# A change to a kernel

A Trainium2 kernel in raw Bass. Each change is traced through the code before it is run; then its result is given, and at the end why.

## The inputs

From the reference program:

~~~python
kernel_name = 'mk_decoder_preln_d1_seqx_r4_e86fe8'
~~~

The reference program's inputs, by name, type and shape:

~~~text
x: float32 [16, 256, 512]
fside_S2_0: float32 [256]
ctx_2048: float32 [16, 256, 512]
L0_attn_w_qkv: float32 [1536, 512]
L0_attn_w_proj: float32 [512, 512]
L0_xattn_k: float32 [32, 512]
L0_ffn_gate_w: float32 [512, 1536]
L0_ffn_up_w: float32 [512, 1536]
L0_ffn_down_w: float32 [1536, 512]
L0_ffn_gate_scale: float32 [1536]
L0_ffn_up_scale: float32 [1536]
L0_ffn_down_scale: float32 [512]
~~~

## The kernel

This version passes the check below. Parts that the changes do not touch are left out, as marked.

~~~python
import itertools
from contextlib import ExitStack
import concourse.bass as bass
from concourse import mybir
F32 = mybir.dt.float32
F16 = mybir.dt.float16
BF16 = mybir.dt.bfloat16
I32 = mybir.dt.int32
ALU = mybir.AluOpType
ACT = mybir.ActivationFunctionType
AXIS = mybir.AxisListType
P = 128
RMAX = bass.bass_isa.ReduceOp.max
EPS = 1e-5
ROUND = 1.5 * 2.0 ** 23
MASKED = -1e30
FP8_STEP = 1.5 * 2.0 ** 20
FP8_MIN_NORMAL = 2.0 ** -6
LAGS = (1, 2, 3, 4, 5)
HIGH_ON_ACT, LOW_ON_DVE = (1, 3, 5, 7), (4,)
class Step:
    def __init__(self, sem):
        self.sem, self.value = sem, 0
class Program:
    def __init__(self, nc, ctx):
        self.nc, self.ctx, self.steps = nc, ctx, {}
        self.queues = {e: [] for e in ("sync", "scalar", "vector", "gpsimd", "tensor")}
    def step(self, name):
        if name not in self.steps:
            self.steps[name] = Step(self.ctx.enter_context(self.nc.semaphore(name)))
        return self.steps[name]
    def put(self, engine, build, after=(), done=None, by=1):
        step = self.step(done) if done else None
        self.queues[engine].append((list(after), build, step, by))
        if step is None:
            return None
        step.value += by
        return (step, step.value)
    def load(self, queue, out, in_, after=(), done=None):
        eng = {"sync": self.nc.sync, "scalar": self.nc.scalar, "gpsimd": self.nc.gpsimd}[queue]
        return self.put(queue, lambda: eng.dma_start(out, in_), after, done, 16)
    def emit(self, block):
        for engine, queue in self.queues.items():
# ... lines 44 to 58 left out
            {"sync": block.sync, "scalar": block.scalar, "vector": block.vector,
             "gpsimd": block.gpsimd, "tensor": block.tensor}[engine](run)
class Ring:
    def __init__(self, tiles):
        self.tiles, self.free, self.at = tiles, [[] for _ in tiles], 0
        self.taken = set()
    def take(self):
        i = self.at % len(self.tiles)
        self.at += 1
        assert i not in self.taken, "a tile is released before it is taken again"
        self.taken.add(i)
        waits, self.free[i] = self.free[i], []
        return i, self.tiles[i], waits
    def release(self, i, *tokens):
        self.taken.discard(i)
        self.free[i] += [t for t in tokens if t is not None]
def decoder_kernel(nc, x, skip, ctx_in, w_qkv, w_proj, k_turned, w_gate, w_up, w_down,
                   gate_scale, up_scale, down_scale, x1_dram, wq8_dram, out, parts=3):
    V, S, G, T = nc.vector, nc.scalar, nc.gpsimd, nc.tensor
    B, N, C = x.shape
    HEADS, D = 16, C // 16
    CB = C // P
    NT = N // P
    M_HEADS, M_POS = k_turned.shape[0], N // k_turned.shape[0]
    INNER = w_gate.shape[1]
    IB = INNER // P
    SCORE_SCALE = float(D) ** -0.5
    with ExitStack() as ctx:
        prog = Program(nc, ctx)
        put, load = prog.put, prog.load
        def sb(where, name, shape, dt):
            return where.enter_context(nc.sbuf_tensor(name, shape, dt))
        def pb(where, name, shape, dt):
            return where.enter_context(nc.psum_tensor(name, shape, dt))
        ident = sb(ctx, "ident", [P, P], F32)
        ident_b = sb(ctx, "ident_b", [P, P], BF16)
        ident_h = sb(ctx, "ident_h", [P, P], F16)
        ones = sb(ctx, "ones", [P, P], F32)
        minus_half = sb(ctx, "minus_half", [P, 4], F32)
        PIECE = 512
        wmax = sb(ctx, "wmax", [P, 2, CB * INNER // PIECE], F32)
        z = put("gpsimd", lambda: G.memset(ident[:], 0.0), done="const")
        put("gpsimd", lambda: G.memset(ones[:], 1.0), done="const")
        put("gpsimd", lambda: G.memset(minus_half[:], -0.5), done="const")
        z = put("gpsimd", lambda: G.affine_select(
            out=ident[:], in_=ident[:], compare_op=ALU.not_equal, fill=1.0, base=0,
            pattern=[[-1, P]], channel_multiplier=1), [z], "const")
        put("gpsimd", lambda: G.tensor_copy(ident_b[:], ident[:]), [z], "const")
        const_ready = put("gpsimd", lambda: G.tensor_copy(ident_h[:], ident[:]), [z], "const")
        misc = Ring([pb(ctx, f"misc{i}", [P, 512], F32) for i in range(2)])
        cols = sb(ctx, "cols", [P, 2 * IB + M_HEADS], F32)
        gs, us, skips = cols[:, 0:IB], cols[:, IB:2 * IB], cols[:, 2 * IB:]
# ... lines 111 to 114 left out
        r1 = load("scalar", rows_s[0:IB, :], gate_scale.rearrange("(b p) -> b p", p=P), [], "rows_in")
        r1 = load("scalar", rows_s[IB:2 * IB, :], up_scale.rearrange("(b p) -> b p", p=P), [], "rows_in")
        r1 = load("scalar", rows_k[:], skip.rearrange("(h i) -> h i", i=M_POS), [], "rows_in")
        z = put("gpsimd", lambda: G.memset(same_seq[:], 1.0), done="const")
        z = put("gpsimd", lambda: G.affine_select(
            out=same_seq[:], in_=same_seq[:], compare_op=ALU.is_ge, fill=0.0, base=0,
            pattern=[[-M_POS, B], [0, M_POS]], channel_multiplier=1), [z], "const")
        same_ready = put("gpsimd", lambda: G.affine_select(
            out=same_seq[:], in_=same_seq[:], compare_op=ALU.is_ge, fill=0.0, base=M_POS - 1,
            pattern=[[M_POS, B], [0, M_POS]], channel_multiplier=-1), [z], "const")
        final = []
        HALVES = 2
        H_HEADS = HEADS // HALVES
        part1 = ctx.enter_context(ExitStack())
        q = lambda *a: sb(part1, *a)
        misc.tiles.append(pb(part1, "misc2", [P, 512], F32))
        misc.free.append([])
        mask_n1 = q("mask_n1", [P, 2, N], BF16)
        mask_kq = q("mask_kq", [P, 4, P], BF16)
        pick = q("pick", [P, H_HEADS, P], BF16)
        wqkvT = q("wqkvT", [P, CB, 3 * C], BF16)
        wprojT = q("wprojT", [P, CB, C], BF16)
        ws = q("ws", [P, 8], F32)
        z = put("gpsimd", lambda: G.memset(mask_n1[:], 0.0), done="const")
        put("gpsimd", lambda: G.affine_select(
            out=mask_n1[:], in_=mask_n1[:], compare_op=ALU.is_ge, fill=MASKED, base=P,
            pattern=[[0, 2], [-1, N]], channel_multiplier=1), [z], "const")
        z = put("gpsimd", lambda: G.memset(mask_kq[:], 0.0), done="const")
        put("gpsimd", lambda: G.affine_select(
            out=mask_kq[:], in_=mask_kq[:], compare_op=ALU.is_ge, fill=MASKED, base=0,
            pattern=[[0, 4], [1, P]], channel_multiplier=-1), [z], "const")
        z = put("gpsimd", lambda: G.memset(pick[:], 1.0), done="const")
        z = put("gpsimd", lambda: G.affine_select(
            out=pick[:], in_=pick[:], compare_op=ALU.is_ge, fill=0.0, base=0,
            pattern=[[-3, H_HEADS], [0, P]], channel_multiplier=1), [z], "const")
        part1_const = put("gpsimd", lambda: G.affine_select(
            out=pick[:], in_=pick[:], compare_op=ALU.is_ge, fill=0.0, base=2,
            pattern=[[3, H_HEADS], [0, P]], channel_multiplier=-1), [z], "const")
        PAIRS = HEADS // 2
        X_TILES, LOAD_AHEAD = 7, 3
        x_ring = Ring([q(f"x_sb{i}", [P, NT, C], F32) for i in range(X_TILES)])
        stats = q("stats", [P, NT, 6], F32)
        small = [q(f"small{i}", [P, 24], F32) for i in range(3)]
        xn = q("xn", [P, NT, C], F32)
        xq = q("xq", [P, NT, C], BF16)
        xqT = Ring([q(f"xqT{i}", [P, CB, N], BF16) for i in range(2)])
        diag = q("diag", [P, NT, P], F32)
        cbc = Ring([q(f"cbc{i}", [P, N], F32) for i in range(2)])
        state = {}
        hold = {"s1": [], "s0": [], "st0": [], "st1": [], "pv": [], "xn": [], "xq": [], "diag": [], "rest": [],
                "mparts": [], "o_sb": [], "oq": [], "oqT": [], "osmall0": [], "osmall1": [], "stats": [], "sm0": [], "sm1": [], "sm2": []}
        def normalise(b):
            st = state[b] = {}
            xi, xs, fr = x_ring.take()
            st["x"] = (xi, xs)
            view = x[b].rearrange("(t p) c -> p t c", p=P)
            got = st["x_in"] = load("sync", xs[:], view, fr, f"x_in{xi}")
            for _ in range(LOAD_AHEAD):
                yield
            sm = small[b % 3]
            key = f"sm{b % 3}"
            mean, var = sm[:, 0:2 * NT:2], sm[:, 1:2 * NT:2]
            rstd, shift, am, inv, c = (sm[:, 4 + 2 * j:6 + 2 * j] for j in range(5))
            for t in range(NT):
                a = put("vector", lambda t=t: V.bn_stats(stats[:, t, :], xs[:, t, :]), [got] + hold["stats"], "ln")
                a = put("vector", lambda t=t: V.bn_aggr(sm[:, 2 * t:2 * t + 2], stats[:, t, :]), [a] + hold[key], "ln")
            hold["stats"] = [a]
            a = put("vector", lambda: V.tensor_scalar(rstd, var, EPS, None, ALU.add), [a], "ln")
            yield
            r = put("gpsimd", lambda: G.tensor_tensor(rstd, rstd, minus_half[:, 0:NT], ALU.pow), [a, const_ready], "rstd")
            yield
            a = put("vector", lambda: V.scalar_tensor_tensor(out=shift, in0=mean, scalar=-1.0, in1=rstd,
                                                             op0=ALU.mult, op1=ALU.mult), [r], "ln")
            yield
            for t in range(NT):
                n = put("scalar", lambda t=t: S.activation(
                    xn[:, t, :], xs[:, t, :], ACT.Identity, bias=shift[:, t:t + 1], scale=rstd[:, t:t + 1]),
                    [a] + hold["xn"], "xn")
            st["ln_done"] = n
            yield
            a = put("vector", lambda: V.tensor_reduce(out=am, in_=xn[:], op=ALU.max, axis=AXIS.X,
                                                      apply_absolute_value=True), [n], "ln")
            a = put("vector", lambda: V.tensor_scalar(am, am, EPS, None, ALU.max), [a], "ln")
            a = put("vector", lambda: V.reciprocal(inv, am), [a], "ln")
            a = put("vector", lambda: V.tensor_scalar(inv, inv, 127.0, None, ALU.mult), [a], "ln")
            a = put("vector", lambda: V.tensor_scalar(c, am, 1.0 / 127.0, None, ALU.mult), [a], "ln")
            st["c"], st["c_ready"] = c, a
            yield
            for t in range(NT):
                n = put("scalar", lambda t=t: S.activation(
                    xn[:, t, :], xn[:, t, :], ACT.Copy, bias=ROUND, scale=inv[:, t:t + 1]), [a, n], "xround")
            for t in range(NT):
                dg = put("gpsimd", lambda t=t: G.tensor_scalar(diag[:, t, :], ident[:], c[:, t:t + 1], 0.0, ALU.mult, ALU.add),
                         [a] + hold["diag"], "diag")
            hold[key] = [n]
            yield
            qz = put("vector", lambda: V.tensor_scalar(xq[:], xn[:], ROUND, None, ALU.subtract), [n] + hold["xq"], "xq")
            hold["xn"] = [qz]
            yield
            mi, bank, fr = misc.take()
            for t in range(NT):
                tr = put("tensor", lambda t=t, bank=bank: T.matmul(
                    bank[:, t * P:(t + 1) * P], ones[:], diag[:, t, :], start=True, stop=True),
                    [dg] + fr, "cbc_pe" if t == NT - 1 else None)
            hold["diag"] = [tr]
            ci, cc, fr = cbc.take()
            e = put("scalar", lambda cc=cc, bank=bank: S.activation(cc[:], bank[:, 0:N], ACT.Copy), [tr] + fr, "cbc")
            misc.release(mi, e)
            st["cbc"] = (ci, cc, e)
            yield
            mi, bank, fr = misc.take()
            bb = bank[:].bitcast(BF16).rearrange("p (c n) -> p c n", c=CB)
            for cb in range(CB):
                for t in range(NT):
                    last = cb == CB - 1 and t == NT - 1
                    tr = put("tensor", lambda cb=cb, t=t, bb=bb: T.transpose(
                        bb[:, cb, t * P:(t + 1) * P], xq[:, t, cb * P:(cb + 1) * P], ident_b[:]),
                        [qz, const_ready] + fr, "xqT_pe" if last else None)
            hold["xq"] = [tr]
            ti, tt, fr = xqT.take()
            yield
            e = put("scalar", lambda tt=tt, bb=bb: S.activation(tt[:], bb, ACT.Copy), [tr] + fr, "xqT")
            misc.release(mi, e)
            st["xqT"] = (ti, tt, e)
            yield
        def drain(gen):
            for _ in gen:
                pass
        WB = 4
        with ExitStack() as prep:
# ... lines 245 to 251 left out
            def advance(gen, steps):
                for _ in range(steps):
                    next(gen, None)
            def magnitude(i):
                return put("vector", lambda: V.tensor_reduce(
                    out=sums[:, i:i + 1], in_=raws[i][:], op=ALU.add, axis=AXIS.XY,
                    apply_absolute_value=True), [got[i]], "wsum")
            def total(pieces, at, ready):
                n = len(pieces)
                mi, bank, fr = misc.take()
                tot = put("tensor", lambda: T.matmul(bank[:, 0:n], ones[:], sums[:, pieces[0]:pieces[0] + n],
                                                     start=True, stop=True), [ready, const_ready] + fr, "wtot")
                t = put("vector", lambda: V.tensor_reduce(out=ws[:, at:at + 1], in_=bank[:, 0:n], op=ALU.add,
                                                          axis=AXIS.X), [tot], "ws")
                misc.release(mi, t)
                t = put("vector", lambda: V.tensor_scalar(ws[:, at:at + 1], ws[:, at:at + 1], 1.0 / (n * C * C), EPS,
                                                          ALU.mult, ALU.max), [t], "ws")
                return put("vector", lambda: V.reciprocal(ws[:, at + 1:at + 2], ws[:, at:at + 1]), [t], "ws")
            def rounded(i, inv, ready):
                return put("scalar", lambda: S.activation(
                    raws[i][:], raws[i][:], ACT.Copy, bias=ROUND, scale=ws[:, inv:inv + 1]),
                    [ready, summed[i]], "wround")
# ... lines 274 to 307 left out
            rounds = [rounded(i, 1, t) for i in range(3)]
            t = put("vector", lambda: V.tensor_tensor(ws[:, 4:5], ws[:, 0:1], ws[:, 0:1], ALU.mult), [t], "ws")
            ws_ready = put("vector", lambda: V.tensor_scalar(ws[:, 4:5], ws[:, 4:5], SCORE_SCALE, None, ALU.mult),
                           [t], "ws")
            advance(norm0, 1)
            w_ready = [ternary(0, rounds[0], wqkvT, 0)]
            drain(norm0)
            w_ready.append(ternary(1, rounds[1], wqkvT, C))
            advance(norm1, LOAD_AHEAD + 3)
            w_ready.append(ternary(2, rounds[2], wqkvT, 2 * C))
            advance(norm1, 2)
            summed.append(magnitude(3))
            t = total([3], 2, summed[3])
            w_ready.append(ternary(3, rounded(3, 3, t), wprojT, 0))
            drain(norm1)
        a = put("vector", lambda: V.tensor_copy(rows_kb[:], rows_k[:].unsqueeze(1).broadcast_to([M_HEADS, B, M_POS])),
                [r1], "tab")
        mi, bank, fr = misc.take()
        put("tensor", lambda bank=bank: T.transpose(bank[:, 0:2 * IB], rows_s[:], ident[0:2 * IB, 0:2 * IB]), [r1] + fr)
        tr = put("tensor", lambda bank=bank: T.transpose(
            bank[:, 2 * IB:2 * IB + M_HEADS], rows_kb[:].rearrange("h b i -> h (b i)"), ident[0:M_HEADS, 0:M_HEADS]),
            [a], "tab_pe")
        tab = put("vector", lambda bank=bank: V.tensor_copy(cols[:], bank[:, 0:2 * IB + M_HEADS]), [tr], "tab")
        misc.release(mi, tab)
        GQ = C // P
        R = P // D
        VW = 2 * D + 1
        FW_AHEAD = 2
# ... lines 336 to 342 left out
        oqT = q("oqT", [P, CB, N], BF16)
        qkt = Ring([q(f"qkt{i}", [P, 2, N], F32) for i in range(3)])
        qkhl = Ring([q(f"qkhl{i}", [P, 2, 2, GQ, N], F16) for i in range(2)])
        packs = Ring([q(f"pack{i}", [P, 2, R, GQ, N], F16) for i in range(2)] + [pack_last])
        v32 = Ring([q(f"v32{i}", [P, C], F32) for i in range(2)])
        vhl = Ring([q(f"vhl{i}", [P, NT, HEADS, VW], F16) for i in range(3)])
        negmax = Ring([q(f"negmax{i}", [P, NT, HEADS], F32) for i in range(2)])
        rest = q("rest", [P, NT, H_HEADS], F32)
        mparts = q("mparts", [P, NT, P], BF16)
        nmT = Ring([q(f"nmT{i}", [P, N], BF16) for i in range(2)])
        pT = Ring([q(f"pT{i}", [P, 6, P], F32) for i in range(3)])
        pH = Ring([q(f"pH{i}", [P, 6, P], F16) for i in range(3)])
        pL = Ring([q(f"pL{i}", [P, 6, P], F16) for i in range(2)])
        osmalls = [q(f"osmall{i}", [P, 3 * NT + NT * HEADS], F32) for i in range(2)]
        attn_banks = part1.enter_context(ExitStack())
        s_n1 = pb(attn_banks, "s_n1", [P, 2, N], F32)
        s_n0 = pb(attn_banks, "s_n0", [P, 512], F32)
        st_diag = pb(attn_banks, "st_diag", [P, 4, P], F32)
        st_off = pb(attn_banks, "st_off", [P, 4, P], F32)
        pv = pb(attn_banks, "pv", [P, 512], F32)
        set_once = put("gpsimd", lambda: G.memset(mparts[:], 0.0), [], "const")
        for i in range(3):
            set_once = put("gpsimd", lambda i=i: G.memset(vhl.tiles[i][:, :, :, 2 * D:VW], 1.0), done="const")
        def project(b):
            st = state[b]
            ti, xT, xT_ready = st["xqT"]
            ci, cc, cc_ready = st["cbc"]
            hi_i, hl, hl_free = qkhl.take()
            packed = []
            c = st["c"]
            per = GQ // 2
            def multiply(g2):
                mi, bank, fr = misc.take()
                qk, g0 = g2 // per, (g2 % per) * 2
                for g in range(2):
                    o0 = qk * C + (g0 + g) * P
                    for cb in range(CB):
                        mm = put("tensor", lambda g=g, o0=o0, cb=cb: T.matmul(
                            bank[:, g * N:(g + 1) * N], wqkvT[:, cb, o0:o0 + P], xT[:, cb, :],
                            start=cb == 0, stop=cb == CB - 1), [xT_ready] + w_ready[qk] + fr,
                            "qk_pe" if g == 1 and cb == CB - 1 else None)
                return mi, bank, mm
            def scaled(mi, bank, mm):
                ki, kt, fr = qkt.take()
                a = put("vector", lambda: V.tensor_tensor(
                    kt[:], bank[:].rearrange("p (g n) -> p g n", g=2), cc[:].unsqueeze(1).broadcast_to([P, 2, N]),
                    ALU.mult), [mm, cc_ready] + fr, "qk_scaled")
                misc.release(mi, a)
                return ki, kt, a
            def high(g2, ki, kt, a):
                qk, g0 = g2 // per, (g2 % per) * 2
                st[("qk", g2)] = put("scalar", lambda: S.activation(hl[:, 0, qk, g0:g0 + 2, :], kt[:], ACT.Copy),
                                     [a] + hl_free, "qk_high")
            def low_pack(g2, ki, kt, a):
                qk, g0 = g2 // per, (g2 % per) * 2
                h = st.pop(("qk", g2))
                lo = put("gpsimd", lambda: G.tensor_tensor(
                    hl[:, 1, qk, g0:g0 + 2, :], kt[:], hl[:, 0, qk, g0:g0 + 2, :], ALU.subtract),
                    [h] + hl_free, "qk_low")
                qkt.release(ki, lo, h)
                if g2 % per == per - 1:
                    if qk == 0:
                        st["pack"] = packs.take()
                    pi, pack, pk_free = st["pack"]
                    for j in range(4):
                        part = j // 2 if qk == 0 else j % 2
                        for r in range(R):
                            got = load("sync", pack[j * D:(j + 1) * D, qk, r, :, :],
                                       hl[r * D:(r + 1) * D, part, qk, :, :],
                                       [h, lo] + pk_free, f"packed{qk}_{pi}")
                    packed.append(got)
            def multiply_v(t):
                mi, bank, fr = misc.take()
                for cb in range(CB):
                    mm = put("tensor", lambda cb=cb: T.matmul(
                        bank[:], xT[:, cb, t * P:(t + 1) * P], wqkvT[:, cb, 2 * C:3 * C],
                        start=cb == 0, stop=cb == CB - 1), [xT_ready] + w_ready[2] + fr, "v_pe" if cb == CB - 1 else None)
                return mi, bank, mm
            def scaled_v(t, mi, bank, mm):
                wi, vf, fr = v32.take()
                a = put("scalar", lambda: S.activation(vf[:], bank[:], ACT.Copy, scale=c[:, t:t + 1]),
                        [mm, st["c_ready"]] + fr, "v_scaled")
                misc.release(mi, a)
                return wi, vf, a
            def split_v(t, wi, vf, a):
                if t == 0:
                    st["v"] = vhl.take()
                _, vt, v_free = st["v"]
                vf3 = vf[:].rearrange("p (h d) -> p h d", h=HEADS)
                h = put("vector", lambda: V.tensor_copy(vt[:, t, :, 0:D], vf3), [a] + v_free, "v_high")
                lo = put("gpsimd", lambda: G.tensor_tensor(
                    vt[:, t, :, D:2 * D], vf3, vt[:, t, :, 0:D], ALU.subtract), [h] + v_free, "v_low")
                v32.release(wi, lo, h)
                return lo
            made, kts = {}, {}
            for step in range(2 * per + 3):
                if step >= 3:
                    low_pack(step - 3, *kts.pop(step - 3))
                if step >= 2 and step - 2 < 2 * per:
                    high(step - 2, *kts[step - 2])
                if step >= 1 and step - 1 < 2 * per:
                    kts[step - 1] = scaled(*made.pop(step - 1))
                    last_scaled = kts[step - 1][2]
                if step < 2 * per:
# ... lines 447 to 457 left out
            cbc.release(ci, last_scaled)
            st["packed"] = packed
            hold[f"sm{b % 3}"].append(v1[2])
            split_v(0, *v0)
            yield
            st["v_ready"] = split_v(1, *v1)
            yield
        def head_at(h):
            return h % R, h // R
        def row_max(b, p):
            st = state[b]
            pi, pack, _ = st["pack"]
            if p == 0:
                st["negmax"] = negmax.take()
            nm, nm_free = st["negmax"][1], st["negmax"][2]
            put("tensor", lambda: T.matmul(s_n1[:], ident_b[:], mask_n1[:], start=True, stop=False),
                [part1_const] + hold["s1"])
            for hh in range(2):
                r, g = head_at(2 * p + hh)
                a1 = put("tensor", lambda hh=hh, r=r, g=g: T.matmul(
                    s_n1[:, hh, :], pack[:, 0, r, g, P:N], pack[:, 1, r, g, :], start=False, stop=hh == 1),
                    st["packed"], "s_pe" if hh else None)
            put("tensor", lambda: T.matmul(s_n0[:, 0:2 * P], ident_b[:], mask_n1[:, :, P:N], start=True, stop=False),
                hold["s0"])
            for hh in range(2):
                r, g = head_at(2 * p + hh)
                a0 = put("tensor", lambda hh=hh, r=r, g=g: T.matmul(
                    s_n0[:, hh * P:(hh + 1) * P], pack[:, 0, r, g, 0:P], pack[:, 1, r, g, 0:P], start=False, stop=hh == 1),
                    done="s_pe" if hh else None)
            st[("s", p)] = (a1, a0)
        def take_max(b, p):
            st = state[b]
            nm, nm_free = st["negmax"][1], st["negmax"][2]
            a1, a0 = st[("s", p)]
            m1 = put("vector", lambda: V.tensor_reduce(out=nm[:, 1, 2 * p:2 * p + 2], in_=s_n1[:], op=ALU.max,
                                                       axis=AXIS.X, negate=True), [a1] + nm_free, "max")
            m0 = put("vector", lambda: V.tensor_reduce(
                out=nm[:, 0, 2 * p:2 * p + 2], in_=s_n0[:, 0:2 * P].rearrange("p (h n) -> p h n", h=2), op=ALU.max,
                axis=AXIS.X, negate=True), [a0], "max")
            hold["s1"], hold["s0"] = [m1], [m0]
            st["max_done"] = m0
        def max_rows(b, half):
            st = state[b]
            ni, nm, _ = st["negmax"]
            nm = nm[:, :, half * H_HEADS:(half + 1) * H_HEADS]
            cols = mparts[:, :, 0:3 * H_HEADS].rearrange("p t (h j) -> p t h j", j=3)
            a = put("vector", lambda: V.tensor_copy(cols[:, :, :, 0], nm), [st["max_done"], set_once] + hold["mparts"], "mpart")
            a = put("vector", lambda: V.tensor_tensor(rest[:], nm, cols[:, :, :, 0], ALU.subtract), [a], "mpart")
            if half == HALVES - 1:
                negmax.release(ni, a)
            a = put("vector", lambda: V.tensor_copy(cols[:, :, :, 1], rest[:]), [a], "mpart")
            a = put("vector", lambda: V.tensor_tensor(cols[:, :, :, 2], rest[:], cols[:, :, :, 1], ALU.subtract), [a], "mpart")
            yield
            mi, bank, fr = misc.take()
            bb = bank[:].bitcast(BF16)
            for t in range(NT):
                tr = put("tensor", lambda t=t, bb=bb: T.transpose(bb[:, t * P:(t + 1) * P], mparts[:, t, :], ident_b[:]),
                         [a] + fr, "mT_pe" if t == NT - 1 else None)
            hold["mparts"] = [tr]
            ni, nt, fr = nmT.take()
            e = put("scalar", lambda nt=nt, bb=bb: S.activation(nt[:], bb[:, 0:N], ACT.Copy), [tr] + fr, "mT")
            misc.release(mi, e)
            st["nmT", half] = (ni, nt, e)
            yield
        def probabilities(b, p):
            st = state[b]
            pi, pack, _ = st["pack"]
            ni, nt, nt_ready = st["nmT", 2 * p // H_HEADS]
            def scores(out, h, key, query, first):
                r, g = head_at(h)
                put("tensor", lambda: T.matmul(out, pack[:, 1, r, g, key * P:(key + 1) * P],
                                               pack[:, 0, r, g, query * P:(query + 1) * P],
                                               start=first, stop=False), hold["st1"])
            def less_maximum(out, h, queries, stop):
                return put("tensor", lambda: T.matmul(out, pick[:, h % H_HEADS, :], nt[:, queries], start=False, stop=stop),
                           [nt_ready], "st_pe")
            put("tensor", lambda: T.matmul(st_diag[:], ident_b[:], mask_kq[:], start=True, stop=False),
                [part1_const] + hold["st0"])
            for hh in range(2):
                for tile in range(2):
                    scores(st_diag[:, 2 * hh + tile, :], 2 * p + hh, tile, tile, False)
                a0 = less_maximum(st_diag[:, 2 * hh:2 * hh + 2, :], 2 * p + hh, slice(0, N), hh == 1)
            for hh in range(2):
                scores(st_off[:, hh, :], 2 * p + hh, 0, 1, True)
                a1 = less_maximum(st_off[:, hh, :], 2 * p + hh, slice(P, N), True)
            st[("st", p)] = (a0, a1)
            if p == HEADS // 2 - 1:
                packs.release(pi, a1)
            if (p + 1) % (PAIRS // HALVES) == 0:
                nmT.release(ni, a1)
        def exponentials(b, p):
            a0, a1 = state[b][("st", p)]
            ti, pt, fr = pT.take()
            e0 = put("scalar", lambda: S.activation(pt[:, 0:4, :], st_diag[:], ACT.Exp, scale=ws[:, 4:5]),
                     [a0, ws_ready] + fr, "exp")
            e1 = put("scalar", lambda: S.activation(pt[:, 4:6, :], st_off[:, 0:2, :], ACT.Exp, scale=ws[:, 4:5]),
                     [a1], "exp")
            hold["st0"], hold["st1"] = [e0], [e1]
            state[b][("e", p)] = (ti, pt, e0, e1)
        def high_part(b, p):
            ti, pt, e0, e1 = state[b][("e", p)]
            hi_i, ph, fr_h = pH.take()
            if p in HIGH_ON_ACT:
                h = put("scalar", lambda: S.activation(ph[:], pt[:], ACT.Copy), [e0, e1] + fr_h, "p_high_act")
            else:
                h = put("vector", lambda: V.tensor_copy(ph[:], pt[:]), [e0, e1] + fr_h, "p_high")
            state[b][("h", p)] = (hi_i, ph, h)
        def low_part(b, p):
            ti, pt, e0, e1 = state[b][("e", p)]
            hi_i, ph, h = state[b][("h", p)]
            lo_i, pl, fr_l = pL.take()
            if p in LOW_ON_DVE:
                lo = put("vector", lambda: V.tensor_tensor(pl[:], pt[:], ph[:], ALU.subtract), [h] + fr_l, "p_low_dve")
            else:
                lo = put("gpsimd", lambda: G.tensor_tensor(pl[:], pt[:], ph[:], ALU.subtract), [h] + fr_l, "p_low")
            pT.release(ti, h, lo)
            state[b][("p", p)] = (hi_i, ph, lo_i, pl, h, lo)
        def weigh(b, p):
# ... lines 576 to 580 left out
            ow, ow_free = st["oraw"][1], st["oraw"][2]
            acc = pv[:, 0:NT * 2 * VW].rearrange("p (t h w) -> p t h w", t=NT, h=2)
            first = True
            for t in range(NT):
                for hh in range(2):
                    terms = [(src, mt) for mt in range(t + 1) for src in (ph, pl)]
                    for n, (src, mt) in enumerate(terms):
                        block = 2 * hh + t if mt == t else 4 + hh
                        last = t == NT - 1 and hh == 1 and n == len(terms) - 1
                        mm = put("tensor", lambda t=t, hh=hh, src=src, mt=mt, block=block, n=n, k=len(terms): T.matmul(
                            acc[:, t, hh, :], src[:, block, :], vt[:, mt, 2 * p + hh, :],
                            start=n == 0, stop=n == k - 1),
                            ([h_ready, lo_ready, v_ready] + hold["pv"]) if first else [], "pv_pe" if last else None)
                        first = False
            st["pv"] = mm
            pH.release(hi_i, mm)
            pL.release(lo_i, mm)
            if p == HEADS // 2 - 1:
                vhl.release(vi, mm)
        def weighed(b, p):
            st = state[b]
            ow, ow_free = st["oraw"][1], st["oraw"][2]
            acc = pv[:, 0:NT * 2 * VW].rearrange("p (t h w) -> p t h w", t=NT, h=2)
            e = put("scalar", lambda: S.activation(ow[:, :, 2 * p:2 * p + 2, :], acc, ACT.Copy),
                    [st["pv"]] + ow_free, "pv_out")
            hold["pv"] = [e]
            st["weighed"] = e
# ... lines 608 to 674 left out
        def ffn_weight_pieces():
            sources = []
            for m, w in ((0, w_gate), (1, w_up)):
                for cb in range(CB):
                    for o in range(INNER // PIECE):
                        sources.append((m, cb * (INNER // PIECE) + o, w[cb * P:(cb + 1) * P, o * PIECE:(o + 1) * PIECE]))
            raws, pows, outs = [], [], []
            def load_raw(n):
                if n < len(sources):
                    ri, raw, fr = fw_raw.take()
                    raws.append((ri, raw, load("sync", raw[:], sources[n][2], fr, f"fw_in{ri}")))
            def powers(n):
                if n < len(sources):
                    ri, raw, got = raws[n]
                    pi, pw, fr = fw_pow.take()
                    a = put("vector", lambda: V.tensor_scalar(
                        pw[:].bitcast(I32), raw[:].bitcast(I32), 0x7F800000, None, ALU.bitwise_and), [got] + fr, "fw")
                    a = put("vector", lambda: V.tensor_scalar(pw[:], pw[:], FP8_MIN_NORMAL, FP8_STEP, ALU.max, ALU.mult),
                            [a], "fw")
                    pows.append((pi, pw, a))
            def add(n):
                ri, raw, _ = raws[n]
                pi, pw, ready = pows[n]
                pows[n] = (pi, pw, put("gpsimd", lambda: G.tensor_tensor(raw[:], raw[:], pw[:], ALU.add), [ready], "fw_add"))
            def take_away(n):
                (ri, raw, _), (pi, pw, added) = raws[n], pows[n]
                oi, wo, fo = fw_out.take()
                a = put("gpsimd", lambda: G.tensor_tensor(wo[:], raw[:], pw[:], ALU.subtract), [added] + fo, "fw_add")
                fw_raw.release(ri, a)
                fw_pow.release(pi, a)
                outs.append((oi, wo, a))
            def keep(n):
                oi, wo, a = outs[n]
                m, at, _ = sources[n]
                r = fw_stored["max"] = put("vector", lambda: V.tensor_reduce(
                    out=wmax[:, m, at:at + 1], in_=wo[:], op=ALU.max, axis=AXIS.X, apply_absolute_value=True),
                    [a], "fw_max")
                stored = load("sync", wq8_dram[m, at], wo[:], [a], f"fw_out{oi}")
                fw_out.release(oi, stored, r)
                fw_stored[oi] = stored
            load_raw(0)
            load_raw(1)
            yield
            for n in range(len(sources) + 1):
                powers(n)
                if n > 0:
                    take_away(n - 1)
                    load_raw(n + 1)
                yield
                if n > 0:
                    keep(n - 1)
                if n < len(sources):
                    add(n)
                yield
        PROB = PAIRS // HALVES + 2
        EXP, HIGH, LOW, WEIGH, WEIGHED = (PROB + i for i in LAGS)
        FINISH = WEIGHED + PAIRS
        NORM_AT, PROJECT_AT = -2 * PAIRS - 4 - LOAD_AHEAD, -PAIRS - 2
        weights = ffn_weight_pieces()
        running = []
        for t in range(PROJECT_AT, B * PAIRS + FINISH + PAIRS + 4):
            def stage(work, lag):
                if 0 <= t - lag < B * PAIRS:
                    work(*divmod(t - lag, PAIRS))
            b, at = divmod(t - NORM_AT, PAIRS)
            if at == 0 and 2 <= b < B:
                running.append(normalise(b))
            b, at = divmod(t - PROJECT_AT, PAIRS)
            if at == 0 and 0 <= b < B:
                running.append(project(b))
            b, at = divmod(t - FINISH, PAIRS)
            if at == 0 and 0 <= b < B:
                running.append(finish(b))
            (b, at), part = divmod(t, PAIRS), PAIRS // HALVES
            if t > 0 and at % part == 0 and t <= B * PAIRS:
                running.append(max_rows(*((b, at // part - 1) if at else (b - 1, HALVES - 1))))
            stage(take_max, 1)
            stage(weighed, WEIGHED)
# ... lines 753 to 756 left out
            stage(row_max, 0)
            stage(probabilities, PROB)
            running = [gen for gen in running if next(gen, "end") != "end"]
            if t >= 0 and t % 5 < 2:
                next(weights, None)
        assert not running
        drain(weights)
        if parts == 1:
            final += list(x1_stored.values()) + list(fw_stored.values())
        part1.close()
        if parts > 1:
            everything = [(s, s.value) for s in prog.steps.values()]
            for engine in prog.queues:
                put(engine, None, everything)
        if parts > 1:
            q = lambda *a: sb(ctx, *a)
            misc.tiles.pop(), misc.free.pop()
            KEPT_BACK, LN_STEPS = 2, 4
            GROUP = 4
            MT = B * M_POS
            L = C
            LB = L // P
            HALF = MT * M_POS // 2
            HB = B // 2
            y_banks = Ring([pb(ctx, f"y{i}", [P, HALF], F32) for i in range(2)])
            gu_banks = Ring([pb(ctx, f"gu{i}", [P, 512], F32) for i in range(4)])
            wg = q("wg", [P, CB, INNER], F16)
            wu = q("wu", [P, CB, INNER], F16)
            wd = q("wd", [P, IB, C], F16)
            down_bc = q("down_bc", [P, C], F32)
            mx = q("mx", [P, 4], F32)
            mall = q("mall", [P, 4], F32)
# ... lines 789 to 806 left out
            GN = GROUP * P
# ... lines 808 to 821 left out
            def gate_up_weights():
                for m, w in ((0, wg), (1, wu)):
                    for cb in range(CB):
                        n = INNER // PIECE
                        gate_up_ready.append(load(
                            "sync", w[:, cb, :].rearrange("p (n c) -> p n c", c=PIECE),
                            wq8_dram[m, cb * n:(cb + 1) * n].rearrange("n p c -> p n c"), [], "gate_up_in"))
                        yield
            def down_weights():
                def fetch(ib):
                    ri, raw, fr = d_raw.take()
                    return ri, raw, load("sync", raw[:], w_down[ib * P:(ib + 1) * P, :], fr, f"d_in{ri}")
# ... lines 834 to 853 left out
            def inverse_std(var, rstd, after):
                a = put("vector", lambda: V.tensor_scalar(rstd, var, EPS, None, ALU.add), after, "m_ln")
                return put("gpsimd", lambda: G.tensor_tensor(rstd, rstd, minus_half[:, 0:rstd.shape[1]], ALU.pow), [a], "m_rstd")
# ... lines 857 to 1033 left out
                def fuse(ib, gi_, gb, g_ok, ui, ub, u_ok):
                    si, sl, fr = sil.take()
                    a = put("scalar", lambda: S.activation(sl[:], gb[:], ACT.Silu, scale=gs[:, ib:ib + 1]),
                            [g_ok, tab] + fr, "f_silu")
                    gu_banks.release(gi_, a)
                    fi, ft, fr = fu.take()
                    f = put("vector", lambda: V.scalar_tensor_tensor(
                        out=ft[:], in0=ub[:], scalar=us[:, ib:ib + 1], in1=sl[:], op0=ALU.mult, op1=ALU.mult),
                        [a, u_ok, scales_ready] + fr, "f_fuse")
                    gu_banks.release(ui, f)
                    sil.release(si, f)
                    return ib, fi, ft, f
                def split(ib, fi, ft, f):
                    h = put("scalar", lambda: S.activation(fuH[:, ib, :], ft[:], ACT.Copy), [f] + hold["fu"], "f_fh")
                    lo = put("gpsimd", lambda: G.tensor_tensor(fuL[:, ib, :], ft[:], fuH[:, ib, :], ALU.subtract),
                             [h] + hold["fu"], "f_fl")
                    fu.release(fi, h, lo)
                    return [h, lo]
# ... lines 1052 to 1104 left out
            def feed(gi):
                yield from feed_in(gi)
                yield from feed_up(gi)
                yield from feed_down(gi)
# ... lines 1109 to 1157 left out
_INS = ["x", "fside_S2_0", "ctx_2048", "L0_attn_w_qkv", "L0_attn_w_proj", "L0_xattn_k", "L0_ffn_gate_w",
        "L0_ffn_up_w", "L0_ffn_down_w", "L0_ffn_gate_scale", "L0_ffn_up_scale", "L0_ffn_down_scale"]
def kernel(**inputs):
# ... lines 1161 to 1165 left out
    for name in _INS:
# ... lines 1167 to 1170 left out
        args.append(nc.dram_tensor(f"in_{name}", a.shape, mybir.dt.from_np(a.dtype), kind="ExternalInput").ap())
    b, n, c = inputs["x"].shape
    inner = inputs["L0_ffn_gate_w"].shape[1]
    x1 = nc.dram_tensor("x1_scratch", (b * n, c), F32, kind="Internal").ap()
    wq8 = nc.dram_tensor("wq8_scratch", (2, c * inner // (P * 512), P, 512), F16, kind="Internal").ap()
    out = nc.dram_tensor("out_y", (b, n, c), F32, kind="ExternalOutput").ap()
# ... lines 1177 to 1180 left out
~~~

## The check

Each version is built for the chip and then run in the instruction-level simulator with its race detector on. The run must end, and the outputs must be finite and agree with the reference within bounds. A version can fail by a data race, a semaphore race, a deadlock, NaN or inf, wrong values, a read of memory that it has not written, or a refusal by the build. The simulator fills memory that was never written with NaN and refuses most reads of bytes that still belong to an earlier tile.

## Change 1, to the kernel above

~~~diff
--- before.py
+++ after.py
@@ -161,7 +161,7 @@
         diag = q("diag", [P, NT, P], F32)
         cbc = Ring([q(f"cbc{i}", [P, N], F32) for i in range(2)])
         state = {}
-        hold = {"s1": [], "s0": [], "st0": [], "st1": [], "pv": [], "xn": [], "xq": [], "diag": [], "rest": [],
+        hold = {"s0": [], "st0": [], "st1": [], "pv": [], "xn": [], "xq": [], "diag": [], "rest": [],
                 "mparts": [], "o_sb": [], "oq": [], "oqT": [], "osmall0": [], "osmall1": [], "stats": [], "sm0": [], "sm1": [], "sm2": []}
         def normalise(b):
             st = state[b] = {}
@@ -194,18 +194,16 @@
             yield
             a = put("vector", lambda: V.tensor_reduce(out=am, in_=xn[:], op=ALU.max, axis=AXIS.X,
                                                       apply_absolute_value=True), [n], "ln")
-            a = put("vector", lambda: V.tensor_scalar(am, am, EPS, None, ALU.max), [a], "ln")
-            a = put("vector", lambda: V.reciprocal(inv, am), [a], "ln")
-            a = put("vector", lambda: V.tensor_scalar(inv, inv, 127.0, None, ALU.mult), [a], "ln")
-            a = put("vector", lambda: V.tensor_scalar(c, am, 1.0 / 127.0, None, ALU.mult), [a], "ln")
+            a = put("vector", lambda: V.tensor_scalar(c, am, EPS, 1.0 / 127.0, ALU.max, ALU.mult), [a], "ln")
+            a = put("vector", lambda: V.reciprocal(inv, c), [a], "ln")
             st["c"], st["c_ready"] = c, a
             yield
             for t in range(NT):
                 n = put("scalar", lambda t=t: S.activation(
                     xn[:, t, :], xn[:, t, :], ACT.Copy, bias=ROUND, scale=inv[:, t:t + 1]), [a, n], "xround")
             for t in range(NT):
-                dg = put("gpsimd", lambda t=t: G.tensor_scalar(diag[:, t, :], ident[:], c[:, t:t + 1], 0.0, ALU.mult, ALU.add),
-                         [a] + hold["diag"], "diag")
+                dg = put("scalar", lambda t=t: S.activation(diag[:, t, :], ident[:], ACT.Copy, scale=c[:, t:t + 1]),
+                         [a, const_ready] + hold["diag"], "diag")
             hold[key] = [n]
             yield
             qz = put("vector", lambda: V.tensor_scalar(xq[:], xn[:], ROUND, None, ALU.subtract), [n] + hold["xq"], "xq")
@@ -355,10 +353,10 @@
         pL = Ring([q(f"pL{i}", [P, 6, P], F16) for i in range(2)])
         osmalls = [q(f"osmall{i}", [P, 3 * NT + NT * HEADS], F32) for i in range(2)]
         attn_banks = part1.enter_context(ExitStack())
-        s_n1 = pb(attn_banks, "s_n1", [P, 2, N], F32)
-        s_n0 = pb(attn_banks, "s_n0", [P, 512], F32)
+        s_n1_banks = Ring([pb(attn_banks, f"s_n1_{i}", [P, 2, N], F32) for i in range(2)])
+        halves = pb(attn_banks, "halves", [P, 4, P], F32)
+        s_n0, st_off = halves[:, 0:2, :], halves[:, 2:4, :]
         st_diag = pb(attn_banks, "st_diag", [P, 4, P], F32)
-        st_off = pb(attn_banks, "st_off", [P, 4, P], F32)
         pv = pb(attn_banks, "pv", [P, 512], F32)
         set_once = put("gpsimd", lambda: G.memset(mparts[:], 0.0), [], "const")
         for i in range(3):
@@ -470,31 +468,33 @@
             if p == 0:
                 st["negmax"] = negmax.take()
             nm, nm_free = st["negmax"][1], st["negmax"][2]
+            i1, s_n1, fr = s_n1_banks.take()
             put("tensor", lambda: T.matmul(s_n1[:], ident_b[:], mask_n1[:], start=True, stop=False),
-                [part1_const] + hold["s1"])
+                [part1_const] + fr)
             for hh in range(2):
                 r, g = head_at(2 * p + hh)
                 a1 = put("tensor", lambda hh=hh, r=r, g=g: T.matmul(
                     s_n1[:, hh, :], pack[:, 0, r, g, P:N], pack[:, 1, r, g, :], start=False, stop=hh == 1),
                     st["packed"], "s_pe" if hh else None)
-            put("tensor", lambda: T.matmul(s_n0[:, 0:2 * P], ident_b[:], mask_n1[:, :, P:N], start=True, stop=False),
+            put("tensor", lambda: T.matmul(s_n0, ident_b[:], mask_n1[:, :, P:N], start=True, stop=False),
                 hold["s0"])
             for hh in range(2):
                 r, g = head_at(2 * p + hh)
                 a0 = put("tensor", lambda hh=hh, r=r, g=g: T.matmul(
-                    s_n0[:, hh * P:(hh + 1) * P], pack[:, 0, r, g, 0:P], pack[:, 1, r, g, 0:P], start=False, stop=hh == 1),
+                    s_n0[:, hh, :], pack[:, 0, r, g, 0:P], pack[:, 1, r, g, 0:P], start=False, stop=hh == 1),
                     done="s_pe" if hh else None)
-            st[("s", p)] = (a1, a0)
+            st[("s", p)] = (i1, s_n1, a1, a0)
         def take_max(b, p):
             st = state[b]
             nm, nm_free = st["negmax"][1], st["negmax"][2]
-            a1, a0 = st[("s", p)]
+            i1, s_n1, a1, a0 = st[("s", p)]
             m1 = put("vector", lambda: V.tensor_reduce(out=nm[:, 1, 2 * p:2 * p + 2], in_=s_n1[:], op=ALU.max,
                                                        axis=AXIS.X, negate=True), [a1] + nm_free, "max")
             m0 = put("vector", lambda: V.tensor_reduce(
-                out=nm[:, 0, 2 * p:2 * p + 2], in_=s_n0[:, 0:2 * P].rearrange("p (h n) -> p h n", h=2), op=ALU.max,
+                out=nm[:, 0, 2 * p:2 * p + 2], in_=s_n0, op=ALU.max,
                 axis=AXIS.X, negate=True), [a0], "max")
-            hold["s1"], hold["s0"] = [m1], [m0]
+            s_n1_banks.release(i1, m1)
+            hold["s0"] = [m0]
             st["max_done"] = m0
         def max_rows(b, half):
             st = state[b]
@@ -550,7 +550,7 @@
             ti, pt, fr = pT.take()
             e0 = put("scalar", lambda: S.activation(pt[:, 0:4, :], st_diag[:], ACT.Exp, scale=ws[:, 4:5]),
                      [a0, ws_ready] + fr, "exp")
-            e1 = put("scalar", lambda: S.activation(pt[:, 4:6, :], st_off[:, 0:2, :], ACT.Exp, scale=ws[:, 4:5]),
+            e1 = put("scalar", lambda: S.activation(pt[:, 4:6, :], st_off, ACT.Exp, scale=ws[:, 4:5]),
                      [a1], "exp")
             hold["st0"], hold["st1"] = [e0], [e1]
             state[b][("e", p)] = (ti, pt, e0, e1)
~~~

### Trace

1. Hunks in order.
 - `hold` loses key `"s1"`.
 - `normalise`: four small DVE ops become two. `c` is `max(am, EPS) / 127` and `inv` is `1 / c`. `diag` moves from gpsimd to ScalarE, adding a wait on `const_ready`; semaphores `ln` and `diag`.
 - Banks: `s_n1` becomes a ring of two, and `s_n0` and `st_off` become slices 0:2 and 2:4 of one tensor `halves`.
 - `row_max`: takes a ring slot, waits `fr` in place of `hold["s1"]`, and writes `s_n0` as `[P, 2, P]`.
 - `take_max`: reads the ring slot, then releases it.
 - `exponentials`: reads `st_off` whole.

2. Is there room in PSUM? Before: `misc` 3, `s_n1`, `s_n0`, `st_diag`, `st_off`, `pv`, which is 8 banks. After: `misc` 3, `s_n1_0`, `s_n1_1`, `halves`, `st_diag`, `pv`, also 8. `halves` is 4 × 128 × 4 = 2048 bytes, exactly one bank. Each `s_n1` tile is 2 × 256 × 4 = 2048 bytes. The space closes.

3. Is the new arithmetic in `normalise` right? `c` takes max with EPS, then the multiply by 1/127, as two fused ops. `reciprocal(inv, c)` waits for it and gives 127 / max(am, EPS), up to rounding. A last-bit change in `inv` could move a rare rounding tie by one step, no more. `c_ready` is now the reciprocal's token, and that op itself waited for `c`, so a waiter on it sees both. This closes.

4. Is `diag` legal and ordered on ScalarE? ACTIVATE takes a per-partition scale pointer; `scaled_v` uses the same form. `ident` is finished before `const_ready`, whose copy waits `[z]` on the affine_select, and the new wait names `const_ready`. The two increments of `diag` come from ScalarE in queue order, and the matmuls wait for the second. The write over an old `diag` waits `hold["diag"] = [tr]`. `c` in slot `b % 3` is next rewritten behind that slot's later chain, which starts after `hold[key]` with `v1[2]`. This closes.

5. Does the `s_n1` ring stay within its assert, and is reuse guarded? At tick 0 `row_max` takes slot 0. At tick 1 `stage(take_max, 1)` runs first and releases slot 0 with `m1`; `row_max` then takes slot 1 with no waits. At tick 2 slot 1 is released, and slot 0 is taken waiting for tick 1's `m1`. A middle tick repeats this. After the last `row_max` the next tick's `take_max` releases the last slot. Write after read is held by `[part1_const] + fr`, and the read waits `a1`. This closes.

6. Shapes: `s_n0` `[P, 2, P]` against `mask_n1[:, :, P:N]` `[P, 2, 128]` agree, as do `s_n0[:, hh, :]` and `st_off[:, hh, :]`, both 128 wide. The reduce over X gives `[P, 2]`, the width of the `nm` slice. Closed.

7. Do two groups in `halves` clear each other's written bits? The Trainium skill's page on PSUM says a `first_mm` matmul clears bits over the whole bank in the quadrants written, without touching data. On the tensor queue `row_max` issues all of its `s_n0` group before `probabilities` issues anything. Inside `probabilities`, each `scores(st_off[:, hh, :], ..., True)` is followed at once by its `less_maximum(..., True)` before the next start. No group is open when another one starts, and matmuls keep program order. The sums are therefore right in value.

8. Can two engines be in bank `halves` at once? The writer is TensorE in both halves; the readers are VectorE (`m0`, on `s_n0`) and ScalarE (`e1`, on `st_off`). All cover 128 partitions, hence every quadrant. The PSUM page of the Trainium skill says two engines in one bank and quadrant at the same time collide even at disjoint columns, reads against reads included.

9. First pair, at a middle tick t. The queue order for TensorE at tick t-1 is `row_max` (s_n1, then s_n0), then `probabilities` (st_diag, then st_off). At tick t, `take_max` puts `m0` on VectorE waiting only `[a0]`, the last `s_n0` matmul of tick t-1. After `a0`, TensorE goes on to `st_diag`, then to `scores(st_off...)`, whose wait is `hold["st1"]`, the previous `e1` on ScalarE. Is anything in that chain behind `m0`? `st_diag` waits `hold["st0"]`, also ScalarE from the previous round, and `nt_ready` belongs to an earlier `max_rows`. None names this `m0`. TensorE can therefore write `st_off` while VectorE reads `s_n0` in the same bank.

10. Second pair. `exponentials` has `LAGS[0] = 1`, so its `e1` at tick t reads `st_off` written at tick t-1, after `[a1]`. At tick t `row_max` writes `s_n0` waiting only `hold["s0"]`, which is `m0`. Could an indirect chain put `e1` first? `m0` depends on `a0`, earlier than `a1` on TensorE. The `s_n1` matmuls now wait `m1` of an older tick. The `st_diag` matmul that waits `e0` comes after `row_max` in the queue. `weigh` works on a round three ticks older than this `e1`; its lines are partly left out, yet its printed waits are `h_ready`, `lo_ready`, `v_ready` and `hold["pv"]`. No printed wait orders the `s_n0` write after `e1`.

11. Third pair: `m0` on VectorE and `e1` on ScalarE, both reading `halves`, wait on different tensor tokens and on nothing of each other. `e1` waits `a1`; the next tick's `m0` waits its own `a0`, itself not behind `e1`. Before the diff each of these accesses had its own bank, so the missing order did no harm there.

12. On a chip, step 10 needs real overlap, not only a missing edge. `a1` releases ScalarE into `e0`, then `e1`; TensorE at the same moment starts the next `row_max`, a mask matmul and two `s_n1` matmuls, then `s_n0`. Those short streams lie beside the two activations, and `m0` was freed well before. The windows are close on each of many rounds.

13. Weighing. The arithmetic, ring and written bits hold; no reader sees a missing write, and no wait forms a new cycle. The fault is the shared bank `halves`: `s_n0` is guarded by `m0` alone and `st_off` by `e1` alone, while each write needs both. It is met from the first ticks in which `row_max` and `probabilities` run together. The forecast is a PSUM bank conflict, counted as a data race.

Verdict before the run: it fails with a data race (chance of passing: 23 in 100).

### Result

The version failed with a data race.

~~~text
PsumBankConflict: PSUM bank conflict (core 0): DVE READ(halves) and the earlier PE WRITE(halves) both use PSUM bank 5, partitions 0-31, and nothing orders them: the earlier instruction is PE instruction #233 and engine DVE is only synchronized with PE instructions through #222.
Prior Instruction I-10871 :  PE Matmult out=[dt.float32@halves_set+384:[[512, 128], [1, 128]]] in=[dt.bfloat16@nmT0_set+128:[[256, 128], [1, 128]], dt.bfloat16@pick_set+128:[[1024, 128], [1, 128]]] start_tensor_calc=False stop_tensor_calc=True tile_size=(128, 128) tile_position=(0, 0)  update:S[st_pe]++1
Current Instruction I-4292 : DVE TensorReduce wait:S[s_pe]>=14 out=[dt.float32@negmax0_set+12:[[32, 128], [1, 2]]] in=[dt.float32@halves_set:[[512, 128], [128, 2], [1, 128]]] op=AluOpType.max axis=AxisListType.X negate=True  update:S[max]++1
~~~

## Trying a fix

Step 9 found it: `m0`, waiting `s_pe` 14, knows PE through #222, while PE #233 writes `halves` at 384, in `st_off`. Steps 10 and 11 name the other pairs. Repair: strict turns, so `take_max` must be queued before `probabilities`, and both writes must wait for both reads.

~~~diff
--- before.py
+++ after.py
@@ -478,5 +478,5 @@
                     st["packed"], "s_pe" if hh else None)
             put("tensor", lambda: T.matmul(s_n0, ident_b[:], mask_n1[:, :, P:N], start=True, stop=False),
-                hold["s0"])
+                hold["s0"] + hold["st1"])
             for hh in range(2):
                 r, g = head_at(2 * p + hh)
@@ -528,5 +528,5 @@
                 put("tensor", lambda: T.matmul(out, pack[:, 1, r, g, key * P:(key + 1) * P],
                                                pack[:, 0, r, g, query * P:(query + 1) * P],
-                                               start=first, stop=False), hold["st1"])
+                                               start=first, stop=False), hold["st1"] + hold["s0"])
             def less_maximum(out, h, queries, stop):
                 return put("tensor", lambda: T.matmul(out, pick[:, h % H_HEADS, :], nt[:, queries], start=False, stop=stop),
@@ -749,5 +749,4 @@
             if t > 0 and at % part == 0 and t <= B * PAIRS:
                 running.append(max_rows(*((b, at // part - 1) if at else (b - 1, HALVES - 1))))
-            stage(take_max, 1)
             stage(weighed, WEIGHED)
             stage(exponentials, EXP)
@@ -756,4 +755,5 @@
             stage(weigh, WEIGH)
             stage(row_max, 0)
+            stage(take_max, 0)
             stage(probabilities, PROB)
             running = [gen for gen in running if next(gen, "end") != "end"]
~~~

The bank now goes `s_n0` write, `m0`, `st_off` write, `e1`, next `s_n0` write, each behind the one before. Every token is put before its waiter, so no cycle arises; the `s_n1` ring still alternates and PSUM stays at 8 banks. The `max_done` that `max_rows` reads becomes a later round's for half 0 and stays the same round's for half 1. The risk is the left-out stage lines, where `exponentials` likely stands before `row_max`, and a hidden second fault in the moved `diag`. Chance of passing: 88 in 100.

The patched version passed the check.

The run confirms that the conflict is gone; the patched version was not run on a chip. The patch cures the fault by ordering the accesses to `halves`. It gives up overlap: the first `scores` matmul, which writes `st_diag` and so is held though that bank needs no such wait, waits for the same tick's `m0`, which follows `m1`, so once `probabilities` runs, the second `s_n1` tile frees no TensorE work. No run tested a hunk alone. The try called the place of `exponentials` only likely, but the context lines of its own diff show it before `stage(row_max, 0)`.

## Why change 1 failed

The message and the Trainium skill's PSUM page give the rule: two engines must not access one bank and quadrant at once, even at disjoint columns. Before the change `s_n0` and `st_off` had a bank each, so one guard per buffer was enough. That page reports `PSUM_COLLISION` and wrong read data, so a chip whose accesses overlap would be harmed (not run).

The trace in hindsight. Step 9 decided it, with the very pair reported; step 13 also placed it rightly in the first tick where both stages run. Step 12 is false in "TensorE at the same moment starts the next `row_max`": the `running` generators advance after `stage(probabilities, PROB)` and can queue tensor work first, as `max_rows` does with its transposes, and the context lines of the patch show `stage(weigh, WEIGH)` before `stage(row_max, 0)`, so the matmuls of `weigh` come first too once that stage runs. Its "The windows are close on each of many rounds" is a guess. Its "`a1` releases ScalarE into `e0`" is false too: `e0` waits for the last `st_diag` matmul, which comes before `a1`. Step 10 leans partly on left-out `weigh` lines. The pairs of steps 10 and 11 are not shown by the message; the patched version orders both. It keeps the arithmetic and the `diag` lines of the change, so its pass agrees with steps 3 and 4, and with step 7 on the shared bank.

To carry over. When two PSUM buffers are merged into one bank and share a quadrant, check that every access to either half is ordered against other engines' accesses to the other half; guards kept per half do not do this by themselves, even with disjoint columns.
